# A change to a kernel

A Trainium2 kernel in Tile for eight cores. Each change is traced through the code before it is run; then its result is given, and at the end why.

## The inputs

From the reference program:

~~~python
kernel_name = 'mk_vit_tower_cls_d1_tok_img768_r4_ffe6b0'
~~~

The reference program's inputs, by name, type and shape, before any split over the cores:

~~~text
x: bfloat16 [8, 3, 128, 128]
cls_tok: bfloat16 [1, 1, 192]
L0_tok_W: bfloat16 [768, 192]
L0_tok_b: bfloat16 [192]
L0_tok_positions: bfloat16 [1, 192, 14, 14]
L0_tok_cls_embedding: bfloat16 [1, 1, 192]
L0_attn_Wqr: bfloat16 [192, 192]
L0_attn_Wqi: bfloat16 [192, 192]
L0_attn_Wkr: bfloat16 [192, 192]
L0_attn_Wki: bfloat16 [192, 192]
L0_attn_Wv: bfloat16 [192, 192]
L0_ffn_attn_q: bfloat16 [4, 192, 768]
L0_ffn_attn_k: bfloat16 [4, 192, 768]
L0_ffn_attn_v: bfloat16 [4, 192, 768]
L0_ffn_attn_o: bfloat16 [4, 768, 192]
L0_ffn_ffn_wi: bfloat16 [4, 192, 768]
L0_ffn_ffn_wo: bfloat16 [4, 768, 192]
L0_ffn_ln1: bfloat16 [4, 192]
L0_ffn_ln2: bfloat16 [4, 192]
L0_ffn_ln_f: bfloat16 [192]
L0_ffn_rel_emb: bfloat16 [32, 12]
L0_ffn_gate_w: bfloat16 [2, 192, 8]
L0_ffn_moe_w1: bfloat16 [2, 8, 192, 768]
L0_ffn_moe_w2: bfloat16 [2, 8, 768, 192]
~~~

## The kernel

This version passes the check below.

~~~python
import ml_dtypes
import numpy as np
import concourse.bass as bass
from concourse import mybir
BF = mybir.dt.bfloat16
F32 = mybir.dt.float32
AF = mybir.ActivationFunctionType
OP = mybir.AluOpType
AX = mybir.AxisListType
ET = mybir.EngineType
N = 66
D = 192
H = 12
L = 4
E = 8
FF = 768
NEG_BUCKETS = [0, 1, 2, 3, 4, 5, 6, 7, 8, 8, 8, 8, 9, 9, 9, 9, 10, 10, 10, 10, 10, 10, 10] + [11] * 9 + [12] * 14 + [13] * 18 + [14] * 2
POS_BUCKETS = [0] + [b + 16 for b in NEG_BUCKETS[1:]]
def input_shard_spec():
    return {"x": (("core_a", "core_b", "hbm"), None, None, None)}
def _consts():
    oh = np.zeros((32, 262), np.float32)
    for i in range(131):
        d = i - 65
        b = POS_BUCKETS[d] if d >= 0 else NEG_BUCKETS[-d]
        oh[b, i] = 1.0
        oh[b, 131 + 130 - i] = 1.0
    c = np.zeros((128, 268), np.float32)
    c[:, 0:128] = np.eye(128)
    for j in range(N):
        c[j, 128 + N - 1 - j] = 1.0
    c[0, 194] = 1.0
    c[1, 195] = 1.0
    c[2, 196 : 194 + N] = 1.0
    c[0:N, 260:268] = np.arange(8)
    return c.astype(ml_dtypes.bfloat16), oh.astype(ml_dtypes.bfloat16)
def kernel(tc, ins, outs):
    nc = tc.nc
    out = outs[0]
    cst_np, oh_np = _consts()
    cst_d = nc.inline_tensor(cst_np, name="cst")
    oh_d = nc.inline_tensor(oh_np, name="oh")
    idf_d = nc.inline_tensor(np.eye(96, 128, dtype=np.float32), name="idf")
    scr = nc.dram_tensor("bias_scr", [12, 262], BF)
    with (
        tc.tile_pool(name="w", bufs=1) as wp,
        tc.tile_pool(name="lw", bufs=3) as lwp,
        tc.tile_pool(name="mw", bufs=8) as mwp,
        tc.tile_pool(name="sb", bufs=2) as sp,
        tc.tile_pool(name="ph", bufs=1, space=bass.MemoryType.PSUM) as php,
        tc.tile_pool(name="pa", bufs=7, space=bass.MemoryType.PSUM) as pap,
    ):
        with tc.manual_schedule(engines={ET.PE, ET.Activation, ET.DVE, ET.Pool, ET.SP}):
            mine = _body(tc, nc, ins, scr, cst_d, oh_d, idf_d, wp, lwp, mwp, sp, php, pap)
        every = mwp.tile([33, 8, 2 * D], BF, name="every", tag="w1")
        with tc.collective(replica_groups=[list(range(8))], shared_outs=[every[:]], sems=1) as cc:
            (recv,) = cc.sems
            inc = cc.remote_dma_broadcast_einops(every[:], mine[:], remote_sem=recv, repeat="R p f -> S p R f")
            cc.wait_inc(recv, inc, acquire=[every[:]])
        nc.sync.dma_start(out=out[:, :, :].rearrange("r (p s) f -> p r (s f)", s=2), in_=every[:])
def _body(tc, nc, ins, scr, cst_d, oh_d, idf_d, wp, lwp, mwp, sp, php, pap):
    V, S, G, T = nc.vector, nc.scalar, nc.gpsimd, nc.tensor
    def ps(shape, dt=F32):
        return pap.tile(shape, dt, name="pa", tag="pa")
    def wt(shape, name, dt=BF):
        return wp.tile(shape, dt, name=name)
    def st(shape, name, dt=F32):
        return sp.tile(shape, dt, name=name, tag=name)
    def mm(o, lhsT, rhs, start=False, stop=True):
        T.matmul(o, lhsT, rhs, start=start, stop=stop, skip_group_check=True)
    x2 = lwp.tile([96, 2, FF], BF, name="x2", tag="wv")[:].rearrange("p a b -> p (a b)")
    xin = ins["x"]
    def load_x(r, c, eng):
        eng.dma_start(
            out=x2[r * 48 + c * 16 : r * 48 + (c + 1) * 16, 8 - 8 * r : 1032 - 8 * r].rearrange("p (a w) -> p a w", a=8),
            in_=xin[0, c, :, :].rearrange("(a i) w -> i a w", i=16),
        )
    wtok_t = wt([96, 8 * D + 32], "wtok")
    wtok = wtok_t[:, 0 : 8 * D].rearrange("p (j d) -> p j d", d=D)
    wtv = ins["L0_tok_W"][:, :].rearrange("(p r j) d -> r p (j d)", j=8, r=2)
    cst = wt([128, 268], "cst_sb")
    posf = wt([96, 2, 14, 14], "posf")
    rows = wt([3, D], "rows")
    relb = wt([32, H], "relb")
    oh = wt([32, 262], "oh_sb")
    lnr = wt([9, D], "lnr")
    idf = wt([96, 128], "idf_sb", F32)
    aw = {nm: wt([96, 2, D], "aw" + nm) for nm in ("Wqr", "Wqi", "Wkr", "Wki", "Wv")}
    def load_aw(nm, eng):
        pat = "(c p) d -> p c d" if nm == "Wv" else "(p c) d -> p c d"
        eng.dma_start(out=aw[nm][:], in_=ins["L0_attn_" + nm][:, :].rearrange(pat, p=96))
    nc.sync.dma_start(out=wtok_t[:, 0 : 8 * D], in_=wtv)
    load_x(0, 2, G)
    load_x(1, 2, G)
    for c in range(2):
        load_x(0, c, nc.scalar)
        load_x(1, c, nc.sync)
    nc.sync.dma_start(out=posf[:], in_=ins["L0_tok_positions"][0].rearrange("(c p) a b -> p c a b", p=96))
    nc.scalar.dma_start(out=cst[:], in_=cst_d[:])
    G.dma_start(out=rows[0:1, :], in_=ins["cls_tok"][0, :, :])
    G.dma_start(out=rows[1:2, :], in_=ins["L0_tok_cls_embedding"][0, :, :])
    G.dma_start(out=rows[2:3, :], in_=ins["L0_tok_b"][:].unsqueeze(0))
    load_aw("Wkr", nc.sync)
    load_aw("Wki", nc.sync)
    load_aw("Wqr", nc.sync)
    load_aw("Wqi", nc.sync)
    load_aw("Wv", nc.sync)
    S.preload_act_table_set("natural_log_exp_and_others")
    G.dma_start(out=relb[:], in_=ins["L0_ffn_rel_emb"][:, :])
    G.dma_start(out=oh[:], in_=oh_d[:])
    G.dma_start(out=lnr[0:4, :], in_=ins["L0_ffn_ln1"][:, :])
    G.dma_start(out=lnr[4:8, :], in_=ins["L0_ffn_ln2"][:, :])
    G.dma_start(out=lnr[8:9, :], in_=ins["L0_ffn_ln_f"][:].unsqueeze(0))
    gw = {}
    def late_loads():
        G.dma_start(out=idf[:], in_=idf_d[:])
        for m in range(2):
            gw[2 * m + 1] = wt([96, 2, E], f"gw{m}")
            G.dma_start(out=gw[2 * m + 1][:], in_=ins["L0_ffn_gate_w"][m].rearrange("(c p) e -> p c e", p=96))
    wq, wk, wv, wo, wi, wf = [], [], [], [], [], []
    w1, w2 = {}, {}
    biasR = wt([N, H, N], "biasR")
    biasT = wt([N, H, N], "biasT")
    tb = wt([12, 262], "tb")
    def padded(pool, name, tag, n):
        t = pool.tile([128, n + 32], BF, name=name, tag=tag)
        G.memset(t[:, n : n + 32], 0.0)
        return t
    def load_layer(l):
        for lst, nm, key in ((wq, "wq", "attn_q"), (wk, "wk", "attn_k"), (wv, "wv", "attn_v")):
            t = lwp.tile([96, 2, FF], BF, name=f"{nm}{l}", tag=nm)
            nc.sync.dma_start(out=t[:], in_=ins["L0_ffn_" + key][l].rearrange("(c p) f -> p c f", p=96))
            lst.append(t)
        t = padded(lwp, f"wo{l}", "wo", 6 * D)
        nc.sync.dma_start(out=t[:, 0 : 6 * D].rearrange("p (t d) -> p t d", d=D), in_=ins["L0_ffn_attn_o"][l].rearrange("(t p) d -> p t d", p=128))
        wo.append(t)
        if l == 0:
            nc.sync.dma_start(out=scr[:, :], in_=tb[:])
        t = lwp.tile([96, 2, FF], BF, name=f"wi{l}", tag="wi")
        nc.sync.dma_start(out=t[:], in_=ins["L0_ffn_ffn_wi"][l].rearrange("(c p) f -> p c f", p=96))
        wi.append(t)
        t = padded(lwp, f"wf{l}", "wf", 6 * D)
        nc.sync.dma_start(out=t[:, 0 : 6 * D].rearrange("p (t x) -> p t x", t=3), in_=ins["L0_ffn_ffn_wo"][l].rearrange("(t p s) d -> p t (s d)", p=128, s=2))
        wf.append(t)
        if l == 0:
            scr_t = scr[:, :].tensor
            nc.sync.dma_start(out=biasR[:], in_=bass.AP(scr_t, 0, [[1, N], [262, H], [1, N]]))
            nc.sync.dma_start(out=biasT[:], in_=bass.AP(scr_t, 131, [[1, N], [262, H], [1, N]]))
    def load_moe(l):
        m = l // 2
        w1[l], w2[l] = [], []
        for e in range(0, E, 2):
            a = mwp.tile([96, 2, 2, FF], BF, name=f"w1_{m}_{e}", tag="w1")
            b = padded(mwp, f"w2_{m}_{e}", "w2", 12 * D)
            nc.sync.dma_start(out=a[:], in_=ins["L0_ffn_moe_w1"][m, e : e + 2].rearrange("e (c p) f -> p e c f", p=96))
            nc.sync.dma_start(out=b[:, 0 : 12 * D].rearrange("p (e t x) -> p e t x", e=2, t=3), in_=ins["L0_ffn_moe_w2"][m, e : e + 2].rearrange("e (t p s) d -> p e t (s d)", p=128, s=2))
            w1[l] += [a[:, 0], a[:, 1]]
            w2[l] += [b[:, 0 : 6 * D + 32], b[:, 6 * D : 12 * D + 32]]
    ident = cst[:, 0:128]
    i66 = cst[0:N, 0:N]
    i96 = cst[0:96, 0:96]
    anti = cst[0:N, 128 : 128 + N]
    sel = cst[0:3, 194 : 194 + N]
    ones_t = wt([128, 512], "ones")
    V.memset(ones_t[:], 1.0)
    ones = ones_t[0:96, 0:128]
    def bank():
        return ps([128, 512])
    def warm(n, t=None):
        t = t or bank()
        for _ in range(n):
            T.matmul(t[:], ones_t[:, 0:128], ones_t[:], start=True, stop=True)
    epst = {}
    for e_ in (1e-5, 1e-6, 1e-11):
        t = wt([128, 1], f"eps{len(epst)}", F32)
        V.memset(t[:], e_)
        epst[e_] = t
    kt0 = wt([128, 3, N], "kt0")
    vm = wt([N, 2, 672], "vm")
    V.memset(vm[:], 0.0)
    V.memset(wtok_t[:, 8 * D :], 0.0)
    ob = wt([N, 672], "ob")
    kbd = [wt([128, 6, 2, N], f"kbd{i}") for i in range(2)]
    vbd = [wt([N, 6, 4, 64], f"vbd{i}") for i in range(2)]
    e01 = wt([N, 2, 128], "e01")
    def late_consts():
        G.memset(ob[:], 0.0)
        G.memset(ob[:].rearrange("p (i w) -> p i w", w=112)[:, :, 0:16], 1.0)
        for i in range(2):
            G.memset(kbd[i][:], 0.0)
            G.memset(vbd[i][:, :, 1:3, :], 0.0)
        G.memset(e01[:], 0.0)
        G.memset(e01[:, 0, 0:64], 1.0)
        G.memset(e01[:, 1, 64:128], 1.0)
    posc = wt([96, 2, 14, 8], "posc")
    pcv = posc[:].rearrange("p c a (b g) -> p (c a) b g", g=4)
    pfv = posf[:].rearrange("p c a (b g) -> p (c a) b g", g=7)
    V.tensor_copy(out=pcv[:, :, :, 0:1], in_=pfv[:, :, :, 0:1])
    V.tensor_copy(out=pcv[:, :, :, 1:4], in_=pfv[:, :, :, 1:6:2])
    def headw(name):
        t = wt([96, 2, H, 32], name)
        return t, t[:].rearrange("p c (t i) w -> p c i t w", i=4)
    wQ1, wQ1v = headw("wQ1")
    wQ2, wQ2v = headw("wQ2")
    wK1, wK1v = headw("wK1")
    wVT = wt([96, 2, D], "wVT")
    def transp(nm):
        tp = ps([96, 2, D], BF)
        for c in range(2):
            for o in range(2):
                dst = tp[:, c, o * 96 : (o + 1) * 96]
                if nm != "Wv":
                    dst = tp[:, c].rearrange("p (h o d) -> p o h d", o=2, d=8)[:, o]
                T.transpose(dst, aw[nm][:, o, c * 96 : (c + 1) * 96], i96)
        return tp, tp[:].rearrange("p c (i t d) -> p c i t d", i=4, d=16)
    hT0_t = php.tile([128, 2, N], F32, name="hT", tag="hT")
    hT0 = hT0_t[0:96]
    warm(8)
    for j in range(8):
        for c in range(2):
            mm(hT0_t[:, c, 2:N], wtok_t[:, j * D + c * 96 : j * D + c * 96 + 128], x2[:, 8 + j : 8 + j + 1009 : 16], start=(j == 0 and c == 0))
    for c in range(2):
        pc = posc[:, c].rearrange("p (b a) g -> p b a g", a=7)
        ho = hT0[:, c, 2:N].rearrange("p (b a g) -> p b a g", a=4, g=8)
        mm(ho[:, :, 0, :], i96, pc[:, :, 0, :])
        mm(ho[:, :, 1:4, :], i96, pc[:, :, 1:6:2, :])
    for c in range(2):
        mm(hT0[:, c, :], rows[:, c * 96 : (c + 1) * 96], sel)
    def chain(ssum, parts, eps, scale, nm, cols=N):
        lg = st([parts, cols], "lg" + nm)
        S.activation(lg[:], ssum, AF.Ln, bias=epst[eps][0:parts, :], scale=scale)
        rs = st([parts, cols], "rs" + nm)
        S.activation(rs[:], lg[:], AF.Exp, scale=-0.5)
        return rs
    def mean_sub(hb, raw, dt, nm):
        ms = ps([128, N])
        for c in range(2):
            mm(ms[:], ones, hb[:, c, :], start=(c == 0))
        hc = st([96, 2, N], "hc" + nm, dt)
        V.scalar_tensor_tensor(hc[:], ms[0:96, :].unsqueeze(1).to_broadcast([96, 2, N]), -1.0 / D, raw[:], op0=OP.mult, op1=OP.add)
        return hc
    def sumsq(sq):
        ss = ps([128, N])
        for c in range(2):
            mm(ss[:], ones, sq[:, c, :], start=(c == 0))
        return ss
    sqp = wt([96, 2, 128], "sqp")
    V.memset(sqp[:], 0.0)
    def sums(sq_, with_col):
        ss = ps([128, N + 1])
        for c in range(2):
            mm(ss[:, 0:N], ones, sq_[:, c, 0:N], start=(c == 0))
        if with_col:
            for c in range(2):
                mm(ss[:, N : N + 1], sq_[:, c, :], ones[:, 0:1])
        return ss
    raw0 = sp.tile([96, 2, N], F32, name="raw0", tag="raw0", bufs=1)
    hb = st([96, 2, N], "hb", BF)
    V.tensor_copy(out=hb[:], in_=hT0)
    S.copy(raw0[:], hT0)
    def put(eng, dst, lo, src, neg=False):
        for c in range(2):
            o_, i_ = dst[:, c, :, :, lo : lo + 16], src[:, c]
            if neg:
                S.mul(o_, i_, -1.0)
            elif eng is S:
                S.copy(o_, i_)
            else:
                eng.tensor_copy(out=o_, in_=i_)
    _, tkr = transp("Wkr")
    put(V, wK1v, 0, tkr)
    _, tki = transp("Wki")
    put(S, wK1v, 16, tki)
    hcb = mean_sub(hb, raw0, BF, "a")
    wb = bank()
    S.activation(sqp[:, :, 0:N], hcb[:], AF.Square)
    _, tqr = transp("Wqr")
    put(V, wQ1v, 0, tqr)
    _, tqi = transp("Wqi")
    warm(2, wb)
    ss = sums(sqp, True)
    put(V, wQ1v, 16, tqi)
    rs1 = chain(ss[:], 128, 1e-5, 1.0 / D, "m", N + 1)
    rs, rsc = rs1[:, 0:N], rs1[0:N, N : N + 1]
    put(S, wQ2v, 16, tqr, neg=True)
    G.tensor_copy(out=wQ2[:, :, :, 0:16], in_=wQ1[:, :, :, 16:32])
    def proj(w, t, c):
        return w[:, c].rearrange("p h d -> p (h d)")[:, t * 128 : (t + 1) * 128]
    k1p = ps([128, 3, N])
    for t in range(3):
        for c in range(2):
            mm(k1p[:, t, :], proj(wK1, t, c), hcb[:, c, :], start=(t == 0 and c == 0))
    V.tensor_tensor(kt0[:], k1p[:], rs.unsqueeze(1).to_broadcast([128, 3, N]), op=OP.mult)
    q12 = wt([128, 6, N], "q12")
    for i, w in enumerate((wQ1, wQ2)):
        qp_ = ps([128, 3, N])
        if i == 1:
            warm(3, wb)
        for t in range(3):
            for c in range(2):
                mm(qp_[:, t, :], proj(w, t, c), hcb[:, c, :], start=(t == 0 and c == 0))
        S.copy(q12[:, 3 * i : 3 * i + 3, :], qp_[:])
    tb_ps = ps([12, 262])
    T.matmul(tb_ps[:], relb[:], oh[:], start=True, stop=True)
    S.copy(tb[:], tb_ps[:])
    load_layer(0)
    load_layer(1)
    load_moe(1)
    load_layer(2)
    late_loads()
    late_consts()
    tp, _ = transp("Wv")
    V.tensor_copy(out=wVT[:], in_=tp[:])
    lnw_f = wt([96, 2, 9], "lnw_f", F32)
    zt = []
    for g in range(2):
        pr = [ps([N, 2, 3, N]) for _ in range(2)]
        for o in range(2):
            for t in range(3):
                for i_ in range(2):
                    r = slice((2 * g + i_) * 32, (2 * g + i_) * 32 + 32)
                    mm(pr[i_][:, o, t, :], q12[r, 3 * o + t, :], kt0[r, t, :], start=(o == 0 and t == 0))
        z = st([N, 2, 3, N], "s2")
        for i_ in range(2):
            s1 = st([N, 2, 3, N], "s1")
            S.activation(s1[:], pr[i_][:], AF.Square, scale=rsc)
            V.scalar_tensor_tensor(z[:, i_], s1[:, 0], 1.6e-17, s1[:, 1], op0=OP.max, op1=OP.add)
        zt.append(z[:].rearrange("p i t q -> p (i t) q"))
        if g == 0:
            v0p = ps([N, D])
            for c in range(2):
                mm(v0p[:], hcb[:, c, :], wVT[:, c, :], start=(c == 0))
            for c in range(2):
                V.tensor_scalar_mul(
                    vm[:, c, :].rearrange("p (i w) -> p i w", w=112)[:, :, 0:16],
                    v0p[:, c * 96 : (c + 1) * 96].rearrange("p (i d) -> p i d", d=16),
                    rsc,
                )
    lzs, mxl, sds = [], [], []
    for g in range(2):
        lz = st([N, 6, N], "s1")
        S.activation(lz[:], zt[g], AF.Ln, scale=0.0625)
        ml = st([N, 6], "ml")
        V.tensor_reduce(ml[:], lz[:], axis=AX.X, op=OP.max)
        lzs.append(lz)
        mxl.append(ml)
    for g in range(2):
        S.activation(zt[g], lzs[g][:], AF.Exp, scale=0.5)
        mx = st([N, 6], "mx")
        S.activation(mx[:], mxl[g][:], AF.Exp, scale=0.5)
        sd = st([N, 6, N], "sd", BF)
        V.tensor_tensor(sd[:], zt[g], mx[:].unsqueeze(2).to_broadcast([N, 6, N]), op=OP.subtract)
        sds.append(sd)
    wb = bank()
    warm(13, wb)
    lnp = ps([96, 2, 10], BF)
    for c in range(2):
        T.transpose(lnp[:, c, 0:9], lnr[:, c * 96 : (c + 1) * 96], ident[0:9, 0:9])
    V.tensor_copy(out=lnw_f[:], in_=lnp[:, :, 0:9])
    iota8 = wt([N, 8], "iota8", F32)
    V.tensor_copy(out=iota8[:], in_=cst[0:N, 260:268])
    h1 = wt([96, 2, N], "h1", F32)
    hb = st([96, 2, N], "hb", BF)
    tqs = []
    for g in range(2):
        tq = ps([N, 6, N], BF)
        for j in range(6):
            T.transpose(tq[:, j, :], sds[g][:, j, :], i66)
        tqs.append(tq)
        warm(1, wb)
    pts = []
    for g in range(2):
        pt = st([N, 6, N], "pt", BF)
        S.activation(pt[:], tqs[g][:], AF.Exp)
        pts.append(pt)
    cns = []
    for g in range(2):
        pt = pts[g]
        sm = ps([128, N])
        for j in range(6):
            mm(sm[:], ob[:, j * 96 : j * 96 + 128], pt[:, j, :], start=(j == 0))
        cx = ps([128, N])
        for j in range(6):
            mm(cx[:], vm[:, g, j * 96 : j * 96 + 128], pt[:, j, :], start=(j == 0))
        lg = st([96, N], "lg0")
        S.activation(lg[:], sm[0:96, :], AF.Ln)
        rc = st([96, N], "rc0")
        S.activation(rc[:], lg[:], AF.Exp, scale=-1.0)
        cn = st([96, N], "cn0")
        V.tensor_tensor(cn[:], cx[0:96, :], rc[:], op=OP.mult)
        cns.append(cn)
    for g in range(2):
        V.tensor_tensor(hb[:, g, :], cns[g][:], raw0[:, g, :], op=OP.add)
        G.tensor_tensor(h1[:, g, :], cns[g][:], raw0[:, g, :], op=OP.add)
    warm(3, wb)
    hc = mean_sub(hb, h1, F32, "b")
    hT_t = php.tile([128, 2, N], F32, name="hT", tag="hT")
    hT = hT_t[0:96]
    hres = wt([96, 2, N], "hres", F32)
    h1T = wt([33, 2, D], "h1T", F32)
    def lnb(col):
        return lnw_f[:, :, col : col + 1].to_broadcast([96, 2, N])
    def bc(rs, n, parts=128):
        return rs[0:parts, :].unsqueeze(1).to_broadcast([parts, n, N])
    def up(w, nx, t, pst, n_, start):
        for c in range(2):
            mm(pst[:, n_, :], w[:, c, t * 128 : (t + 1) * 128], nx[:, c, :], start=(start and c == 0))
    def upf(w, nx, t, pst, n_, start):
        o = (t // 2) * 256 + t % 2
        for c in range(2):
            mm(pst[:, n_, :], w[:, c, o : o + 255 : 2], nx[:, c, :], start=(start and c == 0))
    def down(w, act, t, n_):
        for c in range(2):
            mm(hT_t[:, c, :], w[:, t * D + c * 96 : t * D + c * 96 + 128], act[:, n_, :])
    def downf(w, act, t, n_):
        for c in range(2):
            o = t * D + c * 96
            mm(hT_t[:, c, :], w[:, o : o + 128], act[:, n_, :])
    for l in range(L):
        src = hc[:] if l == 0 else hT
        kb, vb = kbd[l % 2], vbd[l % 2]
        sq = st([96, 2, N], "sq", BF)
        S.activation(sq[:], src, AF.Square)
        hw = st([96, 2, N], "hw", BF)
        V.tensor_tensor(hw[:], src, lnb(l), op=OP.mult)
        qp0, kp0 = ps([128, 3, N]), ps([128, 3, N])
        sb0 = ps([128, 7, N])
        ss = sb0[:, 6, :]
        sps = [sb0[0:N, 0:6, :], ps([N, 6, N])[:]]
        stp = [ps([N, 6, N]) for _ in range(2)]
        qp1 = ps([128, 3, N])
        for g in range(2):
            mm(sps[g], anti, biasR[:, g * 6 : (g + 1) * 6, :], start=True)
        if l == 0:
            warm(2, wb)
        for c in range(2):
            mm(ss, ones, sq[:, c, :])
        for t in range(3):
            up(wq[l], hw, t, qp0, t, t == 0)
        for t in range(3):
            up(wk[l], hw, t, kp0, t, t == 0)
        for t in range(3):
            up(wq[l], hw, 3 + t, qp1, t, t == 0)
        if l == 0:
            rs = chain(ss, 128, 1e-11, (1.0 + 1e-6) / D, "")
            rln = chain(ss[0:96, :], 96, 1e-5, 1.0 / D, "n")
        else:
            rs = chain(ss, 128, 1e-6, 1.0 / D, "")
        nx = st([96, 2, N], "nx", BF)
        G.tensor_tensor(nx[:], hw[:], bc(rs, 2, 96), op=OP.mult)
        if l == 0:
            G.tensor_tensor(hres[:], hc[:], bc(rln, 2, 96), op=OP.mult)
        q = st([128, 6, N], "q", BF)
        V.tensor_tensor(q[:, 0:3, :], qp0[:], bc(rs, 3), op=OP.mult)
        for hh in range(2):
            hs = slice(hh * 64, (hh + 1) * 64)
            V.tensor_tensor(kb[hs, 0:3, hh, :], kp0[hs], rs[hs, :].unsqueeze(1).to_broadcast([64, 3, N]), op=OP.mult)
        V.tensor_tensor(q[:, 3:6, :], qp1[:], bc(rs, 3), op=OP.mult)
        for g in range(2):
            mm(stp[g][:], anti, biasT[:, g * 6 : (g + 1) * 6, :], start=True)
        kp1 = ps([128, 3, N])
        for t in range(3):
            up(wk[l], nx, 3 + t, kp1, t, t == 0)
        for hh in range(2):
            hs = slice(hh * 64, (hh + 1) * 64)
            S.copy(kb[hs, 3:6, hh, :], kp1[hs])
        def scores(g):
            for j in range(3):
                t = 3 * g + j
                mm(sps[g][:, 2 * j : 2 * j + 2, :], q[:, t, :], kb[:, t])
            for j in range(6):
                h = g * 6 + j
                mm(stp[g][:, j, :], kb[:, h // 2, h % 2, :], q[:, h // 2, :])
            ng = st([N, 6], "ng", BF)
            V.tensor_reduce(ng[:], sps[g], axis=AX.X, op=OP.max, negate=True)
            return ng
        def vproj(f, vp, c):
            mm(vp[:], nx[:, c, :], wv[l][:, c, f * 384 : (f + 1) * 384], start=(c == 0))
        def vevac(f, vp, cp):
            cp(vb[:, f * 3 : (f + 1) * 3, 0:4:3, :], vp[:])
        def probs(g, ng):
            for j in range(6):
                mm(stp[g][:, j, :], ng[:, j : j + 1].to_broadcast([N, N]), i66)
            pt = st([N, 6, N], "pt", BF)
            S.activation(pt[:], stp[g][:], AF.Exp)
            return pt
        ngs = [scores(0), scores(1)]
        vp0 = ps([N, 3, 2, 64])
        vproj(0, vp0, 0)
        pts = [probs(0, ngs[0])]
        vproj(0, vp0, 1)
        pts.append(probs(1, ngs[1]))
        vevac(0, vp0, V.tensor_copy)
        vp1 = ps([N, 3, 2, 64])
        vproj(1, vp1, 0)
        vproj(1, vp1, 1)
        vevac(1, vp1, V.tensor_copy)
        if l == 0:
            T.matmul(hT_t[:], idf[:], hres[:], start=True, stop=True, skip_group_check=True)
        lgs = []
        for g in range(2):
            sm = ps([128, 3, N])
            ptv = pts[g][:].rearrange("p (t a) q -> p t a q", a=2)
            for a in range(2):
                mm(sm[:], e01[:, a, :], ptv[:, :, a, :], start=(a == 0))
            lg = sp.tile([128, 3, N], F32, name="lg2", tag="s1")
            S.activation(lg[:], sm[:], AF.Ln)
            lgs.append(lg)
        css, cxs = [], []
        for g in range(2):
            cx = ps([128, 3, N])
            for j in range(6):
                h = g * 6 + j
                a = h % 2
                mm(cx[:, j // 2, :], vb[:, h // 2, 2 * a : 2 * a + 2, :].rearrange("p a d -> p (a d)"), pts[g][:, j, :], start=(j == 0))
            cxs.append(cx)
        for g in range(2):
            rc = sp.tile([128, 3, N], F32, name="rc2", tag="s2")
            S.activation(rc[:], lgs[g][:], AF.Exp, scale=-1.0)
            cs = st([128, 3, N], "cs", BF)
            V.tensor_tensor(cs[:], cxs[g][:], rc[:], op=OP.mult)
            css.append(cs)
        if l == 2:
            hp_ = ps([33, 2, D])
            for s_ in range(2):
                for c in range(2):
                    T.matmul(hp_[:, s_, c * 96 : (c + 1) * 96], h1[:, c, s_ : N : 2], idf[:, 0:96], start=(s_ == 0 and c == 0), stop=True, skip_group_check=True)
            S.copy(h1T[:], hp_[:])
        wb = bank()
        for g in range(2):
            if g == 0 and l != 2:
                warm(3, wb)
            for j in range(3):
                down(wo[l], css[g], g * 3 + j, j)
        moe = l in (1, 3)
        sq = sqp if moe else st([96, 2, N], "sq", BF)
        S.activation(sq[:, :, 0:N], hT, AF.Square)
        ha = st([128, 6, N], "ha", BF)
        hw = st([96, 2, N], "hw", BF)
        V.tensor_tensor(hw[:], hT, lnb(4 + l), op=OP.mult)
        if not moe:
            ss = ps([128, N])
            hps = [ps([128, 3, N]) for _ in range(2)]
            warm(1, wb)
            for c in range(2):
                mm(ss[:], ones, sq[:, c, :], start=(c == 0))
            for t in range(3):
                upf(wi[l], hw, t, hps[0], t, t == 0)
            rs = chain(ss[:], 128, 1e-6, 1.0 / D, "")
            for t in range(3):
                upf(wi[l], hw, 3 + t, hps[1], t, t == 0)
            for g in range(2):
                V.scalar_tensor_tensor(ha[:, 3 * g : 3 * g + 3, :], hps[g][:, 0:3, :], 0.0, bc(rs, 3), op0=OP.max, op1=OP.mult)
            warm(2, wb)
            for t in range(6):
                downf(wf[l], ha, t, t)
            if l == 0:
                load_layer(3)
                load_moe(3)
            continue
        warm(2, wb)
        ss = sums(sqp, True)
        hps = [ps([128, 3, N]) for _ in range(2)]
        gp = ps([N, E])
        for c in range(2):
            mm(gp[:], hw[:, c, :], gw[l][:, c, :], start=(c == 0))
        for g in range(2):
            for t in range(3):
                upf(wi[l], hw, 3 * g + t, hps[g], t, t == 0)
        rs1 = chain(ss[:], 128, 1e-6, 1.0 / D, "m", N + 1)
        rs, rsc = rs1[:, 0:N], rs1[0:N, N : N + 1]
        nx = st([96, 2, N], "nx", BF)
        t8 = st([N, 8], "t8")
        V.max(t8[:], gp[:])
        dl = st([N, 1], "dl")
        V.tensor_tensor(dl[:], t8[:, 1:2], t8[:, 0:1], op=OP.subtract)
        ix = st([N, 8], "ix", mybir.dt.uint32)
        V.max_index(ix[:], t8[:], gp[:])
        V.tensor_tensor(nx[:], hw[:], bc(rs, 2, 96), op=OP.mult)
        ex = st([N, 1], "ex")
        S.activation(ex[:], dl[:], AF.Exp, scale=rsc)
        S.preload_act_table_set("gelu_and_others")
        ixf = st([N, 2], "ixf")
        G.tensor_copy(out=ixf[:], in_=ix[:, 0:2])
        m0 = st([N, E], "m0")
        G.tensor_scalar(m0[:], iota8[:], ixf[:, 0:1], None, op0=OP.is_equal)
        m1 = st([N, E], "m1")
        G.tensor_scalar(m1[:], iota8[:], ixf[:, 1:2], None, op0=OP.is_equal)
        cwb = sp.tile([128, E, N], BF, name="cwb", tag="cwb", bufs=1)
        cw = st([N, E], "cw", BF)
        ges = {}
        def gelu(e, src):
            ge = sp.tile([128, 6, N], BF, name="ge", tag="ge", bufs=5)
            S.activation(ge[:], src[:], AF.Gelu)
            ges[e] = ge
        def w1mm(e, raw=None):
            hp = ps([128, 6, N])
            for t in range(6):
                upf(w1[l][e], nx if raw is None else raw, t, hp, t, t == 0)
            if raw is None:
                gelu(e, hp)
            return hp
        def w2e(e):
            gg = sp.tile([128, 6, N], BF, name="gg", tag="gg", bufs=3)
            V.tensor_tensor(gg[:], ges[e][:], cwb[:, e, :].unsqueeze(1).to_broadcast([128, 6, N]), op=OP.mult)
            for t in range(6):
                downf(w2[l][e], gg, t, t)
        def relu_scaled(g):
            V.scalar_tensor_tensor(ha[:, 3 * g : 3 * g + 3, :], hps[g][:], 0.0, bc(rs, 3), op0=OP.max, op1=OP.mult)
        def cwmm(f):
            cp = ps([128, 4, N])
            for e in range(4):
                mm(cp[:, e, :], cw[:, f * 4 + e : f * 4 + e + 1].to_broadcast([N, 128]), i66, start=(e == 0))
            return cp
        hp0 = w1mm(0, hw)
        w1mm(1)
        relu_scaled(0)
        den = st([N, 1], "den")
        V.tensor_scalar_add(den[:], ex[:], 1.0)
        relu_scaled(1)
        rcp = st([N, 1], "rcp")
        V.reciprocal(rcp[:], den[:])
        cwu = st([N, E], "cwu")
        V.scalar_tensor_tensor(cwu[:], m1[:], ex[:], m0[:], op0=OP.mult, op1=OP.add)
        V.tensor_scalar_mul(cw[:], cwu[:], rcp[:])
        zs = sp.tile([128, 6, N], F32, name="zs", tag="s1")
        V.tensor_tensor(zs[:], hp0[:], bc(rs, 6), op=OP.mult)
        w1mm(2)
        gelu(0, zs)
        for t in range(6):
            downf(wf[l], ha, t, t)
        V.tensor_copy(out=cwb[:, 0:4, :], in_=cwmm(0)[:])
        w1mm(3)
        cp1 = cwmm(1)
        w1mm(4)
        nxt = 5
        for i_, e in enumerate((1, 2, 0, 3, 4, 5, 6, 7)):
            w2e(e)
            if i_ == 1:
                V.tensor_copy(out=cwb[:, 4:8, :], in_=cp1[:])
            if i_ >= 1 and nxt < E:
                w1mm(nxt)
                nxt += 1
                if nxt == E:
                    S.preload_act_table_set("natural_log_exp_and_others")
    sq = st([96, 2, N], "sq", BF)
    S.activation(sq[:], hT, AF.Square)
    fo = sp.tile([96, 2, N], BF, name="fo", tag="fb")
    V.tensor_tensor(fo[:], hT, lnb(8), op=OP.mult)
    ss = ps([33, 2])
    for s_ in range(2):
        for c in range(2):
            mm(ss[:, s_ : s_ + 1], sq[:, c, s_ : N : 2], ones[:, 0:1], start=(s_ == 0 and c == 0))
    ot = ps([33, 2, D], BF)
    for s_ in range(2):
        for c in range(2):
            T.transpose(ot[:, s_, c * 96 : (c + 1) * 96], fo[:, c, s_ : N : 2], i96)
    rs = chain(ss[:], 33, 1e-6, 1.0 / D, "f", 2)
    mine = wt([33, 2 * D], "mine")
    for s_ in range(2):
        V.scalar_tensor_tensor(mine[:, s_ * D : (s_ + 1) * D], ot[:, s_, :], rs[:, s_ : s_ + 1], h1T[:, s_, :], op0=OP.mult, op1=OP.add)
    return mine
~~~

## The check

Each version is built for the chip and then run in the instruction-level simulator with its race detector on. The run must end, and the outputs must be finite and agree with the reference within bounds. A version can fail by a data race, a semaphore race, a deadlock, NaN or inf, wrong values, a read of memory that it has not written, or a refusal by the build. The simulator fills memory that was never written with NaN and refuses most reads of bytes that still belong to an earlier tile. Tile gives a tile its slot at its first write; tiles of one tag take their slots in the order in which the code first writes them, while other ready work may be reordered; a deadlock over slots is found when the kernel is built. The race detector takes semaphore waits and drains, with what follows from them, as order. Queue order serves between TensorE's matmuls and transposes, except in the row-tile case below; on another engine it does not order a compute instruction's write after an earlier compute instruction's read, whatever the distance. It also counts as data races, when nothing orders them, two engines on one PSUM bank and 32-partition quadrant, reads included; two matmuls from different row tiles of one tiling mode into one bank and quadrant; and two Pool instructions in which different Q7 cores both read or both write the same 16 partitions, the cores being counted from each operand's start partition. A wait on an engine's compute instruction covers its earlier compute instructions. Most reads of SBUF or PSUM bytes last written under another tensor's name are refused, padding included.

## Change 1, to the kernel above

~~~diff
--- before.py
+++ after.py
@@ -171,7 +171,7 @@
         for _ in range(n):
             T.matmul(t[:], ones_t[:, 0:128], ones_t[:], start=True, stop=True)
     epst = {}
-    for e_ in (1e-5, 1e-6, 1e-11):
+    for e_ in (1e-5, 1e-6, 1e-11, 1e-18):
         t = wt([128, 1], f"eps{len(epst)}", F32)
         V.memset(t[:], e_)
         epst[e_] = t
@@ -197,13 +197,14 @@
     pfv = posf[:].rearrange("p c a (b g) -> p (c a) b g", g=7)
     V.tensor_copy(out=pcv[:, :, :, 0:1], in_=pfv[:, :, :, 0:1])
     V.tensor_copy(out=pcv[:, :, :, 1:4], in_=pfv[:, :, :, 1:6:2])
-    def headw(name):
-        t = wt([96, 2, H, 32], name)
-        return t, t[:].rearrange("p c (t i) w -> p c i t w", i=4)
-    wQ1, wQ1v = headw("wQ1")
-    wQ2, wQ2v = headw("wQ2")
-    wK1, wK1v = headw("wK1")
-    wVT = wt([96, 2, D], "wVT")
+    blk0 = mwp.tile([96, 4, 2, 384], BF, name="blk0", tag="w1")
+    def headw(i):
+        t = blk0[:, i].rearrange("p c (h w) -> p c h w", w=32)
+        return t, t.rearrange("p c (t i) w -> p c i t w", i=4)
+    wQ1, wQ1v = headw(0)
+    wQ2, wQ2v = headw(1)
+    wK1, wK1v = headw(2)
+    wVT = blk0[:, 3, :, 0:D]
     def transp(nm):
         tp = ps([96, 2, D], BF)
         for c in range(2):
@@ -271,75 +272,90 @@
     put(V, wK1v, 0, tkr)
     _, tki = transp("Wki")
     put(S, wK1v, 16, tki)
-    hcb = mean_sub(hb, raw0, BF, "a")
+    ms = ps([128, N])
+    for c in range(2):
+        mm(ms[:], ones, hb[:, c, :], start=(c == 0))
+    msb = ms[0:96, :].unsqueeze(1).to_broadcast([96, 2, N])
+    hcb = st([96, 2, N], "hca", BF)
+    V.scalar_tensor_tensor(hcb[:], msb, -1.0 / D, raw0[:], op0=OP.mult, op1=OP.add)
     wb = bank()
     S.activation(sqp[:, :, 0:N], hcb[:], AF.Square)
     _, tqr = transp("Wqr")
     put(V, wQ1v, 0, tqr)
+    put(S, wQ2v, 16, tqr, neg=True)
     _, tqi = transp("Wqi")
     warm(2, wb)
     ss = sums(sqp, True)
     put(V, wQ1v, 16, tqi)
+    G.tensor_copy(out=wQ2[:, :, :, 0:16], in_=wQ1[:, :, :, 16:32])
+    raw0c = sp.tile([96, 2, N], F32, name="raw0c", tag="raw0c", bufs=1)
+    V.scalar_tensor_tensor(raw0c[:], msb, -1.0 / D, raw0[:], op0=OP.mult, op1=OP.add)
     rs1 = chain(ss[:], 128, 1e-5, 1.0 / D, "m", N + 1)
     rs, rsc = rs1[:, 0:N], rs1[0:N, N : N + 1]
-    put(S, wQ2v, 16, tqr, neg=True)
-    G.tensor_copy(out=wQ2[:, :, :, 0:16], in_=wQ1[:, :, :, 16:32])
     def proj(w, t, c):
         return w[:, c].rearrange("p h d -> p (h d)")[:, t * 128 : (t + 1) * 128]
-    k1p = ps([128, 3, N])
-    for t in range(3):
-        for c in range(2):
-            mm(k1p[:, t, :], proj(wK1, t, c), hcb[:, c, :], start=(t == 0 and c == 0))
-    V.tensor_tensor(kt0[:], k1p[:], rs.unsqueeze(1).to_broadcast([128, 3, N]), op=OP.mult)
-    q12 = wt([128, 6, N], "q12")
-    for i, w in enumerate((wQ1, wQ2)):
-        qp_ = ps([128, 3, N])
-        if i == 1:
-            warm(3, wb)
+    def project(w):
+        p_ = ps([128, 3, N])
         for t in range(3):
             for c in range(2):
-                mm(qp_[:, t, :], proj(w, t, c), hcb[:, c, :], start=(t == 0 and c == 0))
-        S.copy(q12[:, 3 * i : 3 * i + 3, :], qp_[:])
+                mm(p_[:, t, :], proj(w, t, c), hcb[:, c, :], start=(t == 0 and c == 0))
+        return p_
+    q12 = wt([128, 6, N], "q12")
+    k1p = project(wK1)
+    q1p = project(wQ1)
+    S.copy(q12[:, 0:3, :], q1p[:])
+    V.tensor_tensor(kt0[:], k1p[:], rs.unsqueeze(1).to_broadcast([128, 3, N]), op=OP.mult)
     tb_ps = ps([12, 262])
     T.matmul(tb_ps[:], relb[:], oh[:], start=True, stop=True)
+    tp, _ = transp("Wv")
+    q2p = project(wQ2)
+    S.copy(q12[:, 3:6, :], q2p[:])
     S.copy(tb[:], tb_ps[:])
+    V.tensor_copy(out=wVT, in_=tp[:])
     load_layer(0)
     load_layer(1)
     load_moe(1)
     load_layer(2)
     late_loads()
     late_consts()
-    tp, _ = transp("Wv")
-    V.tensor_copy(out=wVT[:], in_=tp[:])
     lnw_f = wt([96, 2, 9], "lnw_f", F32)
-    zt = []
+    pr = [ps([N, 2, 3, N]) for _ in range(4)]
     for g in range(2):
-        pr = [ps([N, 2, 3, N]) for _ in range(2)]
         for o in range(2):
             for t in range(3):
-                for i_ in range(2):
-                    r = slice((2 * g + i_) * 32, (2 * g + i_) * 32 + 32)
+                for i_ in range(2 * g, 2 * g + 2):
+                    r = slice(i_ * 32, i_ * 32 + 32)
                     mm(pr[i_][:, o, t, :], q12[r, 3 * o + t, :], kt0[r, t, :], start=(o == 0 and t == 0))
-        z = st([N, 2, 3, N], "s2")
-        for i_ in range(2):
-            s1 = st([N, 2, 3, N], "s1")
-            S.activation(s1[:], pr[i_][:], AF.Square, scale=rsc)
-            V.scalar_tensor_tensor(z[:, i_], s1[:, 0], 1.6e-17, s1[:, 1], op0=OP.max, op1=OP.add)
-        zt.append(z[:].rearrange("p i t q -> p (i t) q"))
-        if g == 0:
-            v0p = ps([N, D])
-            for c in range(2):
-                mm(v0p[:], hcb[:, c, :], wVT[:, c, :], start=(c == 0))
-            for c in range(2):
-                V.tensor_scalar_mul(
-                    vm[:, c, :].rearrange("p (i w) -> p i w", w=112)[:, :, 0:16],
-                    v0p[:, c * 96 : (c + 1) * 96].rearrange("p (i d) -> p i d", d=16),
-                    rsc,
-                )
+    v0p = ps([N, D])
+    for c in range(2):
+        mm(v0p[:], hcb[:, c, :], wVT[:, c, :], start=(c == 0))
+    zs_ = [st([N, 2, 3, N], "s2") for _ in range(2)]
+    s1s = []
+    for i_ in range(3):
+        s1 = sp.tile([N, 2, 3, N], F32, name="s1", tag="s1", bufs=3)
+        S.activation(s1[:], pr[i_][:], AF.Square, scale=rsc)
+        s1s.append(s1)
+    s3 = sp.tile([N, 2, 3, N], F32, name="s3", tag="s3", bufs=1)
+    V.tensor_scalar_mul(s3[:], pr[3][:], rsc)
+    s1s.append(s3)
+    def zsum(i_, eng):
+        eng.tensor_tensor(zs_[i_ // 2][:, i_ % 2], s1s[i_][:, 0], s1s[i_][:, 1], op=OP.add)
+    zsum(0, G)
+    V.tensor_tensor(s3[:], s3[:], s3[:], op=OP.mult)
+    zsum(1, V)
+    zsum(3, V)
+    zsum(2, V)
+    zt = [z[:].rearrange("p i t q -> p (i t) q") for z in zs_]
+    for c in range(2):
+        V.tensor_scalar_mul(
+            vm[:, c, :].rearrange("p (i w) -> p i w", w=112)[:, :, 0:16],
+            v0p[:, c * 96 : (c + 1) * 96].rearrange("p (i d) -> p i d", d=16),
+            rsc,
+        )
     lzs, mxl, sds = [], [], []
     for g in range(2):
-        lz = st([N, 6, N], "s1")
-        S.activation(lz[:], zt[g], AF.Ln, scale=0.0625)
+        lz = sp.tile([N, 6, N], F32, name="lz", tag="s1", bufs=3)
+        S.activation(lz[:], zt[g], AF.Ln, bias=epst[1e-18][0:N, :], scale=0.0625)
         ml = st([N, 6], "ml")
         V.tensor_reduce(ml[:], lz[:], axis=AX.X, op=OP.max)
         lzs.append(lz)
@@ -373,7 +389,8 @@
         pt = st([N, 6, N], "pt", BF)
         S.activation(pt[:], tqs[g][:], AF.Exp)
         pts.append(pt)
-    cns = []
+    cnb = st([96, 2, N], "hb", BF)
+    h1c = sp.tile([96, 2, N], F32, name="h1c", tag="h1c", bufs=1)
     for g in range(2):
         pt = pts[g]
         sm = ps([128, N])
@@ -386,14 +403,11 @@
         S.activation(lg[:], sm[0:96, :], AF.Ln)
         rc = st([96, N], "rc0")
         S.activation(rc[:], lg[:], AF.Exp, scale=-1.0)
-        cn = st([96, N], "cn0")
-        V.tensor_tensor(cn[:], cx[0:96, :], rc[:], op=OP.mult)
-        cns.append(cn)
-    for g in range(2):
-        V.tensor_tensor(hb[:, g, :], cns[g][:], raw0[:, g, :], op=OP.add)
-        G.tensor_tensor(h1[:, g, :], cns[g][:], raw0[:, g, :], op=OP.add)
+        V.tensor_tensor(cnb[:, g, :], cx[0:96, :], rc[:], op=OP.mult)
+        V.tensor_tensor(h1c[:, g, :], cnb[:, g, :], raw0c[:, g, :], op=OP.add)
+        G.tensor_tensor(h1[:, g, :], cnb[:, g, :], raw0[:, g, :], op=OP.add)
     warm(3, wb)
-    hc = mean_sub(hb, h1, F32, "b")
+    hc = mean_sub(cnb, h1c, F32, "b")
     hT_t = php.tile([128, 2, N], F32, name="hT", tag="hT")
     hT = hT_t[0:96]
     hres = wt([96, 2, N], "hres", F32)
@@ -503,7 +517,7 @@
             ptv = pts[g][:].rearrange("p (t a) q -> p t a q", a=2)
             for a in range(2):
                 mm(sm[:], e01[:, a, :], ptv[:, :, a, :], start=(a == 0))
-            lg = sp.tile([128, 3, N], F32, name="lg2", tag="s1")
+            lg = sp.tile([128, 3, N], F32, name="lg2", tag="s1", bufs=3)
             S.activation(lg[:], sm[:], AF.Ln)
             lgs.append(lg)
         css, cxs = [], []
@@ -529,7 +543,7 @@
         wb = bank()
         for g in range(2):
             if g == 0 and l != 2:
-                warm(3, wb)
+                warm(2 if l else 3, wb)
             for j in range(3):
                 down(wo[l], css[g], g * 3 + j, j)
         moe = l in (1, 3)
@@ -623,7 +637,7 @@
         cwu = st([N, E], "cwu")
         V.scalar_tensor_tensor(cwu[:], m1[:], ex[:], m0[:], op0=OP.mult, op1=OP.add)
         V.tensor_scalar_mul(cw[:], cwu[:], rcp[:])
-        zs = sp.tile([128, 6, N], F32, name="zs", tag="s1")
+        zs = sp.tile([128, 6, N], F32, name="zs", tag="s1", bufs=3)
         V.tensor_tensor(zs[:], hp0[:], bc(rs, 6), op=OP.mult)
         w1mm(2)
         gelu(0, zs)
~~~

### Trace

1. The hunks in order:
 - `epst` gains a `1e-18` tile.
 - `wQ1`, `wQ2`, `wK1`, `wVT` become views of one `blk0` [96,4,2,384] BF tile, pool `mwp`, tag "w1" (bufs 8).
 - `mean_sub` is inlined. `ms` is read a second time for the new `raw0c`. The negated `put` and the Pool copy move earlier.
 - Projections are reordered. `transp("Wv")` and the `wVT` copy move ahead of the loads, and `warm(3, wb)` goes.
 - Four `pr` banks are used at once. The squares use tag "s1" with bufs=3 and a new `s3`. The sums are split over Pool and DVE. The floor moves into the `Ln` bias.
 - `cnb` (tag "hb") replaces `cn`; `h1c` is new; `hc` comes from `h1c`.
 - `lg2` and `zs` take bufs=3, and one warm count changes.

2. `epst`: the loop names the tile `eps3` and a DVE `memset` writes 128 partitions. The read `epst[1e-18][0:N, :]` is 66 of them. Closed.

3. Does `blk0` fit its tag? It holds 4*2*384 = 3072 elements, 6144 bytes. `w1_*` holds 2*2*768 = 3072 and `every` 8*384 = 3072. All are equal.

4. Can the "w1" slots lock up? First writes in code order are `blk0` (by `put(V, wK1v, 0, tkr)`), four from `load_moe(1)`, four from `load_moe(3)`, then `every`: ten tiles for eight slots. The ninth, the e=6 tile of `load_moe(3)`, waits for `blk0`, whose last reads are `project(wQ2)` and the `v0p` matmuls. Those precede layer 0 on the PE and need nothing from that load. The tenth, `every`, waits for a layer-1 weight, finished long before. The SP queue holds nothing earlier that would be needed. No cycle.

5. Is every read byte of `blk0` written under its name? `wK1` columns 0:16 and 16:32 come from `tkr` and `tki`. `wQ1` gets `tqr` and `tqi`. `wQ2` 16:32 is the negated `tqr`, and 0:16 is the Pool copy of `wQ1` 16:32. For `wVT`, only `blk0[:, 3, :, 0:192]` is written and read; 192:384 is never read. `headw` now returns a 4-D view [96,2,12,32], so `proj` and `wQ2[:, :, :, 0:16]` index the same shape, and `wVT[:, c, :]` is 192 wide. Closed by the writers.

6. PSUM "pa", seven slots. The first writes on the PE are the warm bank, `tkr`, `tki`, `ms`, `tqr`, `tqi`, `wb`, `ss`, `k1p`, `q1p`, `tb_ps`, `tp`, `q2p`. `wb` ends at `warm(2, wb)`. `ms` now lives until `raw0c`. At `tb_ps` the possible live set is `ms`, `tqr`, `ss`, `k1p`, `q1p`, `tb_ps` = 6. `tp` then takes the seventh slot. `ms` is freed by DVE's `raw0c`, placed after `put(V, wQ1v, 16, tqi)`. Neither needs `tp`.

7. `q2p`: it needs `wQ2`, hence the ACT `put` of `tqr` and the Pool copy after DVE's `tqi` put. All are upstream of the projection. ACT's order is put, chain, `q12[:, 0:3]`, `q12[:, 3:6]`, `tb`. DVE's is `raw0c`, `kt0`, `wVT`. Neither queue waits for a PE instruction that waits for it.

8. `pr[0..3]` and `v0p`: five banks. The old `tb_ps` and `q2p` are freed by ACT and `tp` by DVE, both without `pr`. Next `wb` and `lnp` make seven. `tq` 0 needs a release, and `pr[0]` goes after its Square. `sds` already depends on those reads. Then `wb`, `tq` x2, `sm`/`cx` x2 make seven with `lnp` gone; `ms` of "b" needs a release such as `tq`, freed by the Exp in `pts`. The layer loop's allocations are unchanged.

9. Could row tiles meet in one bank? `pr[i_]` receives only operands starting at partition 32*i_. For g=0, tiles 0 and 1 alternate into different banks; for g=1, 2 and 3 do. Bank reuse goes through releases. The Trainium skill, on PSUM, says that different row tiles must not write one bank and quadrant at once; each row tile has its own bank here.

10. Is the `start` flag right? It is set at o==0, t==0 once for each `pr`, clearing that bank's bits. Later columns overwrite where clear. Each output column is written once. Closed.

11. Numbers of `z`. First trip: `s1s[0]` = (rsc*pr0)^2, and `zsum(0, G)` writes `zs_[0][:, 0]`. Last: `s3` = pr3*rsc, then squared, and `zsum(3, V)` writes `zs_[1][:, 1]`. That equals the former Square with scale. `q12` slices 0:3 and 3:6 keep the o=0, o=1 layout. Floor: 0.0625*1.6e-17 = 1e-18. The old floor applied to one component and the new one adds to the sum; both keep Ln finite and matter only near zero.

12. Pool legality: `zsum(0, G)` takes only SBUF operands, all starting at partition 0, so core k stays on its 16 partitions. Its compute predecessors on Pool are memsets and the copy into `wQ2`, all at partition 0. DVE writes the other half of `zs_[0]`, disjoint bytes. The DVE op `V.tensor_tensor(s3, s3, s3)` has the same access pattern in and out, without an overlap shift, and both inputs start in one quadrant.

13. Tag "s1": slots 0, 1, 2 hold the squares. `lz` 0 takes a slot that the sums have freed: it reads `zt[0]`, which needs Pool's sum of `s1s[0]` and DVE's of `s1s[1]` anyway. `lz` 1 reads `zt[1]`, and takes another of the squares' freed slots. Every user (`s1`, `lz`, `lg2`, `zs`) now gives bufs=3, and none keeps 2. Tag "s2": `zs_` takes two slots, as before; `rc2` follows once the reads into `sd` end.

14. Centering: `raw0c` = raw0 − mean, `h1c` = cnb + raw0c, and `hc` = h1c − mean(cnb). That equals (cnb+raw0) minus its mean, since the mean of raw0 comes out already. `h1` still receives the uncentered raw0. The loss is the bf16 rounding of `cn`, relative about 2^-9, entering the residual; routing near a tie could notice, but activations elsewhere are already BF.

15. `cnb` in tag "hb": the second `hb = st(...)` stays, never written or read. With slots given at first write it takes none; `cnb` takes the second slot. DVE's `cnb` reads one PSUM operand (`cx`) and `rc`. Each `cnb[:, g, :]` is written before the DVE and Pool adds that read it.

16. Space falls: 3*1536 + 768 + 528 bytes go, and 1584 + 1584 + 528 + 528 plus one small eps tile arrive. The change `warm(2 if l else 3, wb)` still writes `wb` first in layers 0, 1 and 3. In layer 2 the later `warm(1, wb)` does.

17. Weighing: no ordering, slot or coverage fault emerges. The riskiest new access is `blk0` sharing tag "w1" with the expert weights, closed by its last reads on the PE preceding layer 0. Left over are the small rounding of `cnb` and the unwritten `hb` tile. The forecast is a pass.

Verdict before the run: it passes the check (chance of passing: 85 in 100).

### Result

The version passed the check.

## Why change 1 passed

A near version read memory that it had not written, or went out of bounds:

~~~text
concourse.bass_interp.WorkerFailure: Worker process crashed during simulation: 1 (exit code 1), 2 (exit code 1), 3 (exit code 1), 4 (exit code 1), 5 (exit code 1), 6 (exit code 1), 7 (exit code 1), 8 (exit code 1)
Worker 1 raised RuntimeError: Attempt to read data for sbuf tensor tb_153 (id: 22) accessed memory that's uninitialized
(The other workers' errors are in this exception's `raised`, and on stderr.)
~~~

From that version to this one:

~~~diff
--- before.py
+++ after.py
@@ -311,4 +311,5 @@
     q2p = project(wQ2)
     S.copy(q12[:, 3:6, :], q2p[:])
+    S.copy(tb[:], tb_ps[:])
     V.tensor_copy(out=wVT, in_=tp[:])
     load_layer(0)
@@ -352,5 +353,4 @@
             rsc,
         )
-    S.copy(tb[:], tb_ps[:])
     lzs, mxl, sds = [], [], []
     for g in range(2):
~~~

The fragile place is the pair around `tb`. Inside `load_layer(0)` the DMA `nc.sync.dma_start(out=scr[:, :], in_=tb[:])` reads it, and `biasR` and `biasT` are then filled from `scr`. The only writer is `S.copy(tb[:], tb_ps[:])`. The change moves `tp`, `q2p`, the second `q12` copy and the `wVT` copy around that line, yet leaves it above the call `load_layer(0)`. Tile's read-after-write dependency therefore makes the DMA wait for the ACT copy.

The near version prints the same copy after the `vm` scaling, below `load_layer(0)`. When the DMA was recorded, `tb` had no writer, so it got no wait for one. The later copy could only be ordered as a write after that read. Worker 1's message names `tb_153` as uninitialized. It does not name the reader; the DMA to `scr` is the only read in the printed code. Moving the copy back above the call is the whole difference between the versions.

The deciding rule comes from the code together with Tile's tracking of accesses in program order: a dependency runs only to a writer already recorded. The engine queues alone would not supply it, since ACT writes `tb` and SP issues the DMA. The passing run is the simulator's; a run on a chip is not run.

The trace in hindsight. The forecast was right. Steps 4, 5, 8 and 13 carried it: ten tiles of tag "w1" over eight slots, every read part of `blk0` written, seven banks, three "s1" slots. Step 7 listed `tb` last in ACT's order but never asked whether its write is printed before the DMA in `load_layer(0)`, so the place where the near version broke went untested. Step 17 named `blk0` as the riskiest access instead. The pass settles step 14's doubt about the bf16 `cnb` within the check's bounds, and step 15's about the unwritten `hb` tile in this build. No step rested on left-out lines.

To carry over. When evacuation copies are reordered around helper functions that issue DMAs, look inside each helper for reads of the copied tile, and check that its write is printed before the call: Tile gives a read no wait for a writer recorded later.
